# A change to a kernel

A Trainium2 kernel in Tile. Each change is traced through the code before it is run; then its result is given, and at the end why.

## The inputs

From the reference program:

~~~python
kernel_name = 'mk_sandwich_d1_jaxref_r2_320b6b'
_drawn_inputs = setup_inputs
def setup_inputs(seed: int=0):
    np.random.seed(seed)
    _w = jnp.asarray
    def _L0_attn_setup():
        import jax, jax.numpy as jnp
        import numpy as np
        D_MODEL = 512
        NUM_HEADS = 16
        HEAD_DIM = D_MODEL // NUM_HEADS
        ALPHA = 1.0
        key = jax.random.key(seed)
        ks = jax.random.split(key, 9)
        B, T, D = (2, 1024, D_MODEL)
        s = 1.0 / np.sqrt(D)
        inp = {'x': jax.random.normal(ks[0], (B, T, D), dtype=jnp.float32), 'Wq': jax.random.uniform(ks[1], (D, D), jnp.float32, -s, s), 'bq': jax.random.uniform(ks[2], (D,), jnp.float32, -s, s), 'Wk': jax.random.uniform(ks[3], (D, D), jnp.float32, -s, s), 'bk': jax.random.uniform(ks[4], (D,), jnp.float32, -s, s), 'Wv': jax.random.uniform(ks[5], (D, D), jnp.float32, -s, s), 'bv': jax.random.uniform(ks[6], (D,), jnp.float32, -s, s), 'Wo': jax.random.uniform(ks[7], (D, D), jnp.float32, -s, s), 'bo': jax.random.uniform(ks[8], (D,), jnp.float32, -s, s)}
        return inp
    _L0_attn_in = _L0_attn_setup()
    def _L0_ffn_setup():
        import jax, jax.numpy as jnp
        import numpy as np
        IN_FEATURES = 512
        ACT_BITS = 4
        def _hadamard(size: int) -> np.ndarray:
            h = np.array([[1.0]], dtype=np.float64)
            while h.shape[0] < size:
                h = np.block([[h, h], [h, -h]])
            return (h / np.sqrt(size)).astype(np.float32)
        def _quantize_activations(x, bits=ACT_BITS):
            pos = 2 ** (bits - 1) - 1
            neg = 2 ** (bits - 1)
            scale = jnp.clip(jnp.max(jnp.abs(jax.lax.stop_gradient(x)), axis=-1, keepdims=True), 1e-05) / pos
            q = jnp.clip(jnp.round(x / scale), -neg, pos) * scale
            return x + jax.lax.stop_gradient(q - x)
        def _ternary_quantize_ste(w):
            scale = jnp.clip(jnp.mean(jnp.abs(jax.lax.stop_gradient(w)), axis=1, keepdims=True), 1e-05)
            n = w / scale
            tern = jnp.where(n > 0.5, 1.0, jnp.where(n < -0.5, -1.0, 0.0))
            q = tern * scale
            return w + jax.lax.stop_gradient(q - w)
        key = jax.random.key(seed)
        k1, k2 = jax.random.split(key)
        x = jax.random.normal(k1, (8, 4096, IN_FEATURES), dtype=jnp.float32)
        bound = 1.0 / np.sqrt(IN_FEATURES)
        weight = jax.random.uniform(k2, (512, IN_FEATURES), dtype=jnp.float32, minval=-bound, maxval=bound)
        return {'x': x, 'weight': weight}
    _L0_ffn_in = _L0_ffn_setup()
    _d = {'L0_attn_x': _L0_attn_in['x'], 'L0_attn_Wq': _L0_attn_in['Wq'], 'L0_attn_bq': _L0_attn_in['bq'], 'L0_attn_Wk': _L0_attn_in['Wk'], 'L0_attn_bk': _L0_attn_in['bk'], 'L0_attn_Wv': _L0_attn_in['Wv'], 'L0_attn_bv': _L0_attn_in['bv'], 'L0_attn_Wo': _L0_attn_in['Wo'], 'L0_attn_bo': _L0_attn_in['bo'], 'L0_ffn_weight': _L0_ffn_in['weight']}
    _x0 = _d['L0_attn_x']
    _d['L0_attn_x'] = jax.random.normal(jax.random.fold_in(jax.random.key(seed), 1), (8, 1024, 512), dtype=_x0.dtype)
    del _x0
    return _d
def setup_inputs(seed=0):
    import zlib
    import numpy as np
    out = dict(_drawn_inputs(seed))
    spreads = {}
    factors = {}
    for name, (base, spread) in spreads.items():
        noise = np.random.default_rng([zlib.crc32(name.encode()), seed]).standard_normal(out[name].shape)
        drawn = base * np.exp(spread * noise) if base else spread * noise
        out[name] = jnp.asarray(drawn.astype(out[name].dtype))
    for name, factor in factors.items():
        out[name] = (out[name] * factor).astype(out[name].dtype)
    return out
~~~

## The kernel

This version passes the check below. Parts that the changes do not touch are left out, as marked.

~~~python
import math
from contextlib import ExitStack
import concourse.bass as bass
import concourse.tile as tile
from concourse import mybir
from concourse.masks import make_identity
from concourse._compat import with_exitstack
F32 = mybir.dt.float32
BF16 = mybir.dt.bfloat16
I32 = mybir.dt.int32
AF = mybir.ActivationFunctionType
ALU = mybir.AluOpType
AX = mybir.AxisListType
P = 128
B, T, D = 8, 1024, 512
H, HD = 16, 32
KD = D // P
CT = 512
NCHUNK = T // CT
TPC = CT // P
HPG = P // HD
NG = H // HPG
EPS = 1e-5
SCALE_MIN = 1e-5
QPOS = 7.0
MASKED = -3.0e38
ROUND = 12582912.0
ROOT_HD = math.sqrt(HD)
SLACK = 1.01
BAND_LIMIT = 12.5
NORM, REST = 4, 13
@with_exitstack
def sandwich_kernel(
    ctx: ExitStack,
# ... lines 35 to 47 left out
):
    nc = tc.nc
    PSUM = bass.MemoryType.PSUM
    xf = x.rearrange("b t d -> (b t) d")
    of = out.rearrange("b t d -> (b t) d")
    const = ctx.enter_context(tc.tile_pool(name="const", bufs=1))
    ident = const.tile([P, P], F32, name="ident")
    make_identity(nc, ident)
    ident_bf = const.tile([P, P], BF16, name="ident_bf")
    nc.vector.tensor_copy(ident_bf, ident)
    neghalf = const.tile([P, TPC], F32, name="neghalf")
    nc.gpsimd.memset(neghalf, -0.5)
    round_col = const.tile([P, 1], F32, name="round_col")
    nc.gpsimd.memset(round_col, ROUND)
    half1 = const.tile([P, 1], F32, name="half1")
    nc.gpsimd.memset(half1, 0.5)
    ones = const.tile([P, P], F32, name="ones")
    nc.gpsimd.memset(ones, 1.0)
    decay_cols = const.tile([P, 2, 2], F32, name="decay_cols")
    for own in range(2):
        for h in range(2):
            nc.gpsimd.iota(
                decay_cols[:, own, h : h + 1],
                pattern=[[0, 1]],
                base=-(P // 4 + h * P // 2 + (0 if own else P)),
                channel_multiplier=1,
                allow_small_or_imprecise_dtypes=True,
            )
    nc.gpsimd.memset(decay_cols[P // 2 :, 1, 0:1], MASKED)
    head_rows = const.tile([P, HD], BF16, name="head_rows")
# ... lines 78 to 80 left out
    bq_sb = const.tile([P, KD], F32, name="bq_sb")
    bk_sb = const.tile([P, KD], F32, name="bk_sb")
    bvT_sb = const.tile([P, KD], F32, name="bvT_sb")
    had_sb = const.tile([P, P], F32, name="had_sb")
    had0_sb = const.tile([P, P], F32, name="had0_sb")
    bqk_step = const.tile([P, 2, 2], F32, name="bqk_step")
    bo2 = const.tile([P, D], F32, name="bo2")
    allmax = const.tile([P, 1], F32, name="allmax")
    nc.gpsimd.memset(allmax, 0.0)
    ternT = const.tile([P, KD, D], BF16, name="ternT")
    wscale_row = const.tile([P, D], F32, name="wscale_row")
    def rstd_of(small, var, n, name):
        r = small.tile([P, n], F32, tag=f"rstd{n}", name=name)
        nc.gpsimd.tensor_scalar(r, var, EPS, None, ALU.add)
        nc.gpsimd.tensor_tensor(r, r, neghalf[:, :n], ALU.pow)
        return r
    def stats(small, src, name):
        st = small.tile([P, 6], F32, tag="st", name=f"st_{name}")
        mv = small.tile([P, 2], F32, tag="mv", name=f"mv_{name}")
        nc.vector.bn_stats(st, src)
        nc.vector.bn_aggr(mv, st)
        return mv
    def norm_in(pools, row0, xnT, t, name):
        xc = pools.row.tile([P, D], F32, tag="xc", name=f"xc_{name}", bufs=2)
        nc.sync.dma_start(xc, xf[row0, :])
        yield
        mv = stats(pools.small, xc, f"n_{name}")
        r = rstd_of(pools.small, mv[:, 1:2], 1, f"rstd_n_{name}")
        xn = pools.row.tile([P, D], F32, tag="xn", name=f"xn_{name}", bufs=1)
        nmr = pools.small.tile([P, 1], F32, tag="nmr", name=f"nmr_{name}")
        nc.gpsimd.tensor_scalar(nmr, mv[:, 0:1], r, -1.0, ALU.mult, ALU.mult)
        yield
        nc.scalar.activation(xn, xc, AF.Identity, bias=nmr, scale=r)
        yield
        pt = pools.ps_m.tile([P, KD, P], F32, tag="pm", name=f"xnT_ps_{name}")
        for k in range(KD):
            nc.tensor.transpose(pt[:, k, :], xn[:, k * P : (k + 1) * P], ident)
        nc.scalar.copy(xnT[:, :, t * P : (t + 1) * P], pt)
        yield
    def project(pools, name, lhs, rhs):
        ps = pools.ps_m.tile([P, D], F32, tag="pm", name=f"{name}_ps")
        for k in range(KD):
            nc.tensor.matmul(ps, lhs(k), rhs(k), start=(k == 0), stop=(k == KD - 1))
        return ps
    def project_qk(pools, which, w, bias_sb, dst, xnT, o, n):
        osl = slice(o * P, (o + 1) * P)
        ps = project(pools, f"{which}_{n}_{o}", lambda k: w[:, k, osl], lambda k: xnT[:, k, :])
        nc.scalar.activation(dst[:, o, :], ps, AF.Identity, bias=bias_sb[:, o : o + 1])
    def project_v(pools, w, v, xnT, t, n):
        tsl = slice(t * P, (t + 1) * P)
        ps = project(pools, f"v_{n}_{t}", lambda k: xnT[:, k, tsl], lambda k: w[:, k, :])
        nc.scalar.copy(v[:, t, :], ps)
    def rest(pools, n, row0, oT):
        row, small = pools.row, pools.small
        xr = row.tile([P, D], F32, tag="xr", name=f"xr_{n}", bufs=2)
        nc.sync.dma_start(xr, xf[row0, :])
        yield
        ps = project(pools, f"o_{n}", oT, lambda k: wo_sb[:, k, :])
        yield
        y = row.tile([P, D], F32, tag="y", name=f"y_{n}", bufs=1)
        nc.vector.tensor_tensor(y, ps, bo2, ALU.add)
        mva = stats(small, y, f"a_{n}")
        ra = rstd_of(small, mva[:, 1:2], 1, f"rstd_a_{n}")
        ca = small.tile([P, 1], F32, tag="ca", name=f"ca_{n}")
        nc.gpsimd.tensor_scalar(ca, mva[:, 0:1], ra, -1.0, ALU.mult, ALU.mult)
        yield
        x1 = row.tile([P, D], F32, tag="x1", name=f"x1_{n}", bufs=3)
        nc.vector.scalar_tensor_tensor(x1, y, ra, xr, ALU.mult, ALU.add)
        half = D // 2
        u = row.tile([P, D], F32, tag="u", name=f"u_{n}", bufs=1)
        nc.vector.tensor_tensor(u[:, :half], x1[:, :half], x1[:, half:], ALU.add)
        nc.vector.tensor_tensor(u[:, half:], x1[:, :half], x1[:, half:], ALU.subtract)
        u4 = u.rearrange("p (a b c) -> p a b c", a=2, b=2)
        w = row.tile([P, 2, 2, P], F32, tag="w", name=f"w_{n}", bufs=1)
        nc.vector.tensor_tensor(w[:, :, 0, :], u4[:, :, 0, :], u4[:, :, 1, :], ALU.add)
        nc.vector.tensor_tensor(w[:, :, 1, :], u4[:, :, 0, :], u4[:, :, 1, :], ALU.subtract)
        yield
        pt = pools.ps_m.tile([P, KD, P], F32, tag="pm", name=f"wT_ps_{n}")
        for k in range(KD):
            nc.tensor.transpose(pt[:, k, :], w[:, k // 2, k % 2, :], ident)
        wT = row.tile([P, KD, P], F32, tag="wT", name=f"wT_{n}", bufs=1)
        nc.scalar.copy(wT, pt)
        yield
        xh = pools.ps_m.tile([P, D], F32, tag="pm", name=f"h_{n}_ps")
        for k in range(KD):
            nc.tensor.matmul(
                xh[:, k * P : (k + 1) * P],
                wT[:, k, :],
                had_sb if k else had0_sb,
                start=True,
                stop=True,
            )
        sq = row.tile([P, D], BF16, tag="xh2", name=f"xh2_{n}", bufs=1)
        var = small.tile([P, 1], F32, tag="var", name=f"var_{n}")
        nc.scalar.activation(sq, xh, AF.Square, accum_out=var)
        rb = small.tile([P, 1], F32, tag="rstd1", name=f"rstd_b_{n}")
        nc.gpsimd.tensor_scalar(rb, var, 1.0 / D, EPS, ALU.mult, ALU.add)
        nc.gpsimd.tensor_tensor(rb, rb, neghalf[:, :1], ALU.pow)
        yield
        sc = small.tile([P, 1], F32, tag="sc", name=f"sc_{n}")
        nc.vector.tensor_reduce(sc, xh, AX.X, ALU.max, apply_absolute_value=True)
        nc.vector.tensor_scalar(sc, sc, rb, SCALE_MIN, ALU.mult, ALU.max)
        isc = small.tile([P, 1], F32, tag="isc", name=f"isc_{n}")
        nc.vector.reciprocal(isc, sc)
        nc.vector.tensor_scalar(isc, isc, rb, QPOS, ALU.mult, ALU.mult)
        yield
        qf = row.tile([P, D], F32, tag="qf", name=f"qf_{n}", bufs=1)
        nc.scalar.activation(qf, xh, AF.Identity, bias=round_col, scale=isc)
        qi = row.tile([P, D], BF16, tag="qi", name=f"qi_{n}", bufs=1)
        nc.vector.tensor_scalar(qi, qf, ROUND, QPOS, ALU.subtract, ALU.min)
        yield
        pq = pools.ps_m.tile([P, KD, P], BF16, tag="pm", name=f"qiT_ps_{n}")
        for k in range(KD):
            nc.tensor.transpose(pq[:, k, :], qi[:, k * P : (k + 1) * P], ident_bf)
        qiT = row.tile([P, KD, P], BF16, tag="qiT", name=f"qiT_{n}", bufs=1)
        nc.scalar.copy(qiT, pq)
        yield
        acc = project(pools, f"f_{n}", lambda k: qiT[:, k, :], lambda k: ternT[:, k, :])
        yield
        y2 = row.tile([P, D], F32, tag="y2", name=f"y2_{n}", bufs=1)
        nc.vector.scalar_tensor_tensor(y2, acc, sc, wscale_row, ALU.mult, ALU.mult)
        yield
        mvc = stats(small, y2, f"c_{n}")
        rc = rstd_of(small, mvc[:, 1:2], 1, f"rstd_c_{n}")
        cc = small.tile([P, 1], F32, tag="cc", name=f"cc_{n}")
        nc.gpsimd.tensor_scalar(cc, mvc[:, 0:1], rc, -1.0, ALU.mult, ALU.mult)
        nc.gpsimd.tensor_tensor(cc, cc, ca, ALU.add)
        yield
        nc.scalar.activation(y2, y2, AF.Identity, bias=cc, scale=rc)
        nc.gpsimd.tensor_tensor(y2, y2, x1, ALU.add)
        nc.sync.dma_start(of[row0, :], y2)
        yield
    class Pools:
        pass
    class Banks:
        def __init__(self, pool):
            self.pool, self.turn, self.named = pool, 0, None
        def tile(self, shape, dtype, tag, name):
            at, self.named = self.turn if self.named is None else self.named, None
            self.turn = (at + 1) % 3
            return self.pool.tile(shape, dtype, tag=f"{tag}{at}", name=name)
    def band():
        es = ExitStack()
        pools = Pools()
        pools.row = es.enter_context(tc.tile_pool(name="row", bufs=2))
        pools.small = es.enter_context(tc.tile_pool(name="small", bufs=4))
        big = es.enter_context(tc.tile_pool(name="big", bufs=2))
        wts = es.enter_context(tc.tile_pool(name="wts", bufs=1))
        pools.ps_m = Banks(es.enter_context(tc.tile_pool(name="ps_m", bufs=1, space=PSUM)))
        ps_s = es.enter_context(tc.tile_pool(name="ps_s", bufs=1, space=PSUM))
        ps_a = es.enter_context(tc.tile_pool(name="ps_a", bufs=1, space=PSUM))
        small, row = pools.small, pools.row
        class Chunk:
            def __init__(self, at):
                self.at = at
                self.b, self.c = divmod(at, NCHUNK)
                self.n = f"{self.b}_{self.c}"
                self.rests = []
        def norm_tile(ch, t):
            if t == 0:
                ch.xnT = big.tile([P, KD, CT], F32, tag="xnT", name=f"xnT_{ch.n}")
            r0 = ch.b * T + ch.c * CT + t * P
            return norm_in(pools, slice(r0, r0 + P), ch.xnT, t, f"{ch.n}_{t}")
        def norms_of(ch, which, srcs):
            ps = pools.ps_m.tile([P, CT], F32, tag="pm", name=f"n{which}_{ch.n}")
            for g, sq in enumerate(srcs):
                nc.tensor.matmul(
                    ps[g * HD : (g + 1) * HD, :], head_rows, sq, start=True, stop=True
                )
            return ps
        def largest_of(ch, which, ps):
            m = small.tile([P, 1], F32, tag=f"m{which}", name=f"m{which}_{ch.n}")
            nc.vector.tensor_reduce(m, ps, AX.X, ALU.max)
            return m
        def squares(ch, which, src):
            sq = row.tile([P, KD, CT], BF16, tag="sq", name=f"sq{which}_{ch.n}", bufs=1)
            for o in range(0, KD, 2):
                nc.scalar.activation(sq[:, o : o + 2, :], src[:, o : o + 2, :], AF.Square)
            return [sq[:, o, :] for o in range(KD)]
        HB = 2
        HW = HB * P
        class Weight:
            def __init__(self, w, name):
                self.w, self.name = w, name
                self.a11, self.a12 = w[:, :HB, :HW], w[:, HB:, :HW]
                self.a21, self.a22 = w[:, :HB, HW:], w[:, HB:, HW:]
            def combine(self, engine):
                made = []
                for i in (1, 2, 4):
                    made.append(wts.tile([P, HB, HW], F32, name=f"{self.name}_s{i}"))
                s1, s2, s4 = made
                engine.tensor_tensor(s1, self.a21, self.a22, ALU.add)
                engine.tensor_tensor(s2, s1, self.a11, ALU.subtract)
                engine.tensor_tensor(s4, self.a12, s2, ALU.subtract)
                engine.tensor_tensor(self.a21, self.a11, self.a21, ALU.subtract)
                engine.tensor_scalar(self.a22, self.a22, -1.0, None, ALU.mult)
                self.parts = {
                    1: self.a11, 2: self.a12, 3: s4, 4: self.a22, 5: s1, 6: s2, 7: self.a21,
                }
        class Projections:
            ORDER = (1, 2, 6, 7, 5, 4, 3)
            def __init__(self, ch, before):
                self.ch, self.before, self.done, self.undrained = ch, before, 0, []
                ch.qT = big.tile([P, KD, CT], F32, tag="qT", name=f"qT_{ch.n}")
                ch.kT = big.tile([P, KD, CT], F32, tag="kT", name=f"kT_{ch.n}")
                ch.v = big.tile([P, TPC, D], F32, tag="v", name=f"v_{ch.n}")
            def combine(self, which):
                x = self.ch.xnT
                b11, b12 = x[:, :HB, :HW], x[:, :HB, HW:]
                b21, b22 = x[:, HB:, :HW], x[:, HB:, HW:]
                if which == 0:
                    t = big.tile([P, KD, HB, HW], F32, tag="T", name=f"T_{self.ch.n}", bufs=1)
                    self.t = t
                    nc.gpsimd.tensor_tensor(t[:, 0], b12, b11, ALU.subtract)
                    nc.gpsimd.tensor_tensor(t[:, 1], b22, t[:, 0], ALU.subtract)
                    self.parts = {1: b11, 2: b21, 3: b22, 5: t[:, 0], 6: t[:, 1]}
                else:
                    t = self.t
                    nc.gpsimd.tensor_tensor(t[:, 2], b22, b12, ALU.subtract)
                    nc.gpsimd.tensor_tensor(t[:, 3], t[:, 1], b21, ALU.subtract)
                    self.parts.update({7: t[:, 2], 4: t[:, 3]})
            def product(self):
                kind, at = divmod(self.done, len(self.ORDER))
                self.done += 1
                which = self.ORDER[at]
                name = f"{'qkv'[kind]}{which}_{ch.n}"
                w, x = weights[kind].parts[which], self.parts[which]
                ps = pools.ps_m.tile([P, HB, HW], F32, tag="pm", name=f"{name}_ps")
                for o in range(HB):
                    osl = slice(o * P, (o + 1) * P)
                    for i in range(HB):
                        a, b = (x, w) if kind == 2 else (w, x)
                        nc.tensor.matmul(
                            ps[:, o, :], a[:, i, osl], b[:, i, :], start=(i == 0), stop=(i == HB - 1)
                        )
                self.undrained.append((kind, which, ps, name))
            def drain(self):
                ch = self.ch
                kind, which, ps, name = self.undrained.pop(0)
                dst = (ch.qT, ch.kT, ch.v)[kind]
                lo, hi = slice(0, HB), slice(HB, KD)
                left, right = slice(0, HW), slice(HW, 2 * HW)
                c11, c22 = dst[:, lo, left], dst[:, hi, right]
                c12, c21 = dst[:, lo, right], dst[:, hi, left]
                if kind == 2:
                    c12, c21 = c21, c12
                if which == 1:
                    self.u = row.tile([P, HB, HW], F32, tag="u2", name=f"u2_{name}", bufs=2)
                    if kind == 2:
                        nc.scalar.copy(self.u, ps)
                    else:
                        for o in range(HB):
                            nc.scalar.activation(
                                self.u[:, o, :],
                                ps[:, o, :],
                                AF.Identity,
                                bias=(bq_sb, bk_sb)[kind][:, o : o + 1],
                            )
                elif which == 2:
                    nc.vector.tensor_tensor(c11, ps, self.u, ALU.add)
                elif which == 6:
                    nc.vector.tensor_tensor(self.u, ps, self.u, ALU.add)
                elif which == 7:
                    self.u3 = row.tile([P, HB, HW], F32, tag="u3", name=f"u3_{name}", bufs=1)
                    if kind == 2:
                        nc.vector.tensor_tensor(self.u3, ps, self.u, ALU.add)
                    else:
                        for o in range(HB):
                            nc.vector.scalar_tensor_tensor(
                                self.u3[:, o, :],
                                ps[:, o, :],
                                bqk_step[:, kind, o : o + 1],
                                self.u[:, o, :],
                                ALU.add,
                                ALU.add,
                            )
                elif which == 5:
                    nc.vector.tensor_tensor(c22, ps, self.u3, ALU.add)
                    nc.vector.tensor_tensor(self.u, ps, self.u, ALU.add)
                elif which == 4:
                    nc.vector.tensor_tensor(c21, ps, self.u3, ALU.add)
                else:
                    nc.vector.tensor_tensor(c12, ps, self.u, ALU.add)
            def square(self):
                ch = self.ch
                self.sq = squares(ch, "k", ch.kT) if self.done >= 14 else squares(ch, "q", ch.qT)
            def bound(self):
                self.which = "q" if self.done < 14 else "k"
                self.norms = norms_of(self.ch, self.which, self.sq)
            def largest(self):
                if self.which == "q":
                    self.ch.mq = largest_of(self.ch, "q", self.norms)
                else:
                    self.ch.mk = largest_of(self.ch, "k", self.norms)
                    self.multiply()
            def multiply(self):
                ch, before = self.ch, self.before
                if ch.c:
                    mk = small.tile([P, 1], F32, tag="mkb", name=f"mkb_{ch.n}")
                    nc.vector.tensor_tensor(mk, ch.mk, before.mk, ALU.max)
                    mb = small.tile([P, 1], F32, tag="mb", name=f"mb_{ch.n}")
                    nc.vector.tensor_tensor(mb, ch.mq, before.mq, ALU.max)
                    nc.vector.tensor_tensor(mb, mb, mk, ALU.mult)
                    nc.vector.tensor_tensor(allmax, allmax, mb, ALU.max)
                else:
                    mk = ch.mk
                m2 = small.tile([P, 1], F32, tag="m2", name=f"m2_{ch.n}")
                nc.vector.tensor_tensor(m2, ch.mq, mk, ALU.mult)
                self.diag = diagonal(m2, ch.n)
            def shift(self):
                ch = self.ch
                shift = small.tile([P, 1], F32, tag="shift", name=f"shift_{ch.n}")
                nc.gpsimd.tensor_tensor(shift, spread_max(self.diag, ch.n), half1, ALU.pow)
                nc.gpsimd.tensor_scalar(shift, shift, -SLACK, -0.5, ALU.mult, ALU.add)
                nc.gpsimd.tensor_scalar(shift, shift, ROUND, None, ALU.add)
                nc.gpsimd.tensor_scalar(shift, shift, ROUND, None, ALU.subtract)
                ch.bias = small.tile([P, 2, 2], F32, tag="bias", name=f"bias_{ch.n}")
                nc.gpsimd.tensor_scalar(ch.bias, decay_cols, shift, None, ALU.add)
        def diagonal(col, n):
            diag = row.tile([P, P], F32, tag="diag", name=f"diag_{n}", bufs=1)
            nc.vector.tensor_scalar(diag, ident, col, None, ALU.mult)
            return diag
        def spread_max(diag, n):
            ps = pools.ps_m.tile([P, P], F32, tag="pm", name=f"m_ps_{n}")
            nc.tensor.matmul(ps, ones, diag, start=True, stop=True)
            m = small.tile([P, 1], F32, tag="spread", name=f"spread_{n}")
            nc.vector.tensor_reduce(m, ps, AX.X, ALU.max)
            return m
        class Unit:
            def __init__(self, ch, before, u):
                self.ch, self.before = ch, before
                self.half, self.g = divmod(u, NG)
                self.oT = ch.oT[self.half]
                self.n = f"{ch.n}_{self.half}_{self.g}"
                self.first = ch.c == 0 and self.half == 0
            def keys(self, which):
                m = 2 * self.half + which
                return (self.before, TPC - 1) if m < 0 else (self.ch, m)
            PARTS = ((0, 0, 2 * P, P), (-1, 0, P, 0), (1, P, P, 3 * P))
            def parts(self):
                return [p for p in self.PARTS if not (self.first and p[0] < 0)]
            def scores(self):
                ch, g = self.ch, self.g
                q0 = 2 * self.half * P
                s = ps_s.tile([P, HPG, 4 * P], F32, tag="s", name=f"s_{self.n}")
                for which, qc, w, sc in self.parts():
                    kc, at = self.keys(which)
                    for hh in range(HPG):
                        hsl = slice(hh * HD, (hh + 1) * HD)
                        nc.tensor.matmul(
                            s[:, hh, sc : sc + w],
                            kc.kT[hsl, g, at * P : (at + 1) * P],
                            ch.qT[hsl, g, q0 + qc : q0 + qc + w],
                            start=True,
                            stop=True,
                        )
                pr = big.tile([P, HPG, 2, 2, P], F32, tag="pr", name=f"pr_{self.n}")
                s5 = s.rearrange("p h (r o c) -> p h r o c", r=2, o=2)
                for own in range(2):
                    r0 = 1 if self.first and not own else 0
                    for h in range(2):
                        cols = slice(h * P // 2, (h + 1) * P // 2)
                        nc.scalar.activation(
                            pr[:, :, r0:, own, cols],
                            s5[:, :, r0:, own, cols],
                            AF.Exp,
                            bias=ch.bias[:, own, h : h + 1],
                        )
                self.pr = pr
            def mask(self):
                own = self.pr[:, :, :, 1, :]
                nc.gpsimd.affine_select(
                    out=own,
                    in_=own,
                    compare_op=ALU.is_ge,
                    fill=0.0,
                    base=0,
                    pattern=[[0, HPG], [0, 2], [1, P]],
                    channel_multiplier=-1,
                )
            def add_keys(self):
                self.both = big.tile([P, HPG, 2, P], F32, tag="both", name=f"both_{self.n}", bufs=1)
                pr, r0 = self.pr, 1 if self.first else 0
                nc.gpsimd.tensor_tensor(
                    self.both[:, :, r0:], pr[:, :, r0:, 0, :], pr[:, :, r0:, 1, :], ALU.add
                )
                if self.first:
                    nc.gpsimd.tensor_copy(self.both[:, :, 0], pr[:, :, 0, 1, :])
            def values(self):
                av = ps_a.tile([P, 2, 2 * P], F32, tag="av", name=f"av_{self.n}")
                pr = self.pr.rearrange("p h r o c -> p h (r o c)")
                parts = self.parts()
                for at_part, (which, qc, w, sc) in enumerate(parts):
                    kc, at = self.keys(which)
                    for hh in range(HPG):
                        h = self.g * HPG + hh
                        nc.tensor.matmul(
                            av[hh * HD : (hh + 1) * HD, 0, qc : qc + w],
                            kc.v[:, at, h * HD : (h + 1) * HD],
                            pr[:, hh, sc : sc + w],
                            start=(at_part == 0),
                            stop=(at_part == len(parts) - 1),
                            skip_group_check=True,
                        )
                for hh in range(HPG):
                    nc.tensor.matmul(
                        av[hh * HD : (hh + 1) * HD, 1, :],
                        ones[:, :HD],
                        self.both[:, hh].rearrange("p r c -> p (r c)"),
                        start=True,
                        stop=True,
                        skip_group_check=True,
                    )
                self.av = av
            def divide(self):
                av = self.av
                nblk = 2 * P // HD
                st = row.tile([P, nblk, HD], F32, tag="st", name=f"sumT_{self.n}", bufs=1)
                nc.vector.transpose(st.rearrange("p b c -> p (b c)"), av[:, 1, :])
                rc = small.tile([P, nblk], F32, tag="rc", name=f"rc_{self.n}")
                nc.vector.reciprocal(rc, st[:, :, 0])
                rn = row.tile([P, nblk, HD], F32, tag="rn", name=f"rn_{self.n}", bufs=1)
                nc.vector.transpose(rn, rc.unsqueeze(2).to_broadcast([P, nblk, HD]))
                nc.vector.tensor_tensor(
                    self.oT[:, self.g, :], av[:, 0, :], rn.rearrange("p b c -> p (b c)"), ALU.mult
                )
        chunks = [Chunk(at) for at in range(B * NCHUNK)]
        def start_rest(ch, t):
            half, tt = divmod(t, 2)
            oT = ch.oT[half]
            r0 = ch.b * T + ch.c * CT + t * P
            return rest(
                pools,
                f"{ch.n}_{t}",
                slice(r0, r0 + P),
                lambda k: oT[:, k, tt * P : (tt + 1) * P],
            )
        x0 = big.tile([P, TPC, D], F32, tag="pr", name="x0")
        for t in range(TPC):
            nc.sync.dma_start(x0[:, t, :], xf[t * P : (t + 1) * P, :])
        ahead_norms = [norm_tile(chunks[1], t) for t in range(TPC)]
        for g in ahead_norms[:3]:
            next(g)
        wq_sb, wk_sb, wv_sb, wf_sb = load_weights(wts, big)
        weights = [Weight(w, n) for w, n in ((wq_sb, "wq"), (wk_sb, "wk"), (wv_sb, "wv"))]
        ch = chunks[0]
        ch.xnT = big.tile([P, KD, CT], F32, tag="xnT", name=f"xnT_{ch.n}")
        mv = small.tile([P, TPC, 2], F32, tag="mv4", name="mv_x0", bufs=1)
        for t in range(TPC):
            st = small.tile([P, 6], F32, tag="st", name=f"st_x0_{t}")
# ... lines 531 to 533 left out
        for t in range(TPC):
            xn = row.tile([P, D], F32, tag="xn", name=f"xn_{ch.n}_{t}", bufs=1)
# ... lines 536 to 538 left out
            pt = pools.ps_m.tile([P, KD, P], F32, tag="pm", name=f"xnT_ps_{ch.n}_{t}")
            for k in range(KD):
                nc.tensor.transpose(pt[:, k, :], xn[:, k * P : (k + 1) * P], ident)
            nc.scalar.copy(ch.xnT[:, :, t * P : (t + 1) * P], pt)
        first = Projections(ch, None)
        prep = prepare(pools, wf_sb)
        transposing = None
        for i in range(3 * KD):
            if i in (1, 3, 5, 7):
                transposing = ahead_norms.pop(0)
                for _ in range(3 if i == 7 else 2):
                    next(transposing)
            which, o = divmod(i, KD)
            if which == 0:
                project_qk(pools, "k", wk_sb, bk_sb, ch.kT, ch.xnT, o, ch.n)
            elif which == 1:
                project_qk(pools, "q", wq_sb, bq_sb, ch.qT, ch.xnT, o, ch.n)
            else:
                project_v(pools, wv_sb, ch.v, ch.xnT, o, ch.n)
            if i == 1:
# ... lines 559 to 561 left out
            if i == KD - 1:
                weights[1].combine(nc.gpsimd)
                sqk = squares(ch, "k", ch.kT)
            elif i == KD:
                ch.mk = largest_of(ch, "k", norms_of(ch, "k", sqk))
            elif i == 2 * KD - 1:
                weights[0].combine(nc.gpsimd)
                first.sq = squares(ch, "q", ch.qT)
            elif i == 2 * KD:
                ch.mq = largest_of(ch, "q", norms_of(ch, "q", first.sq))
                first.multiply()
            elif i == 2 * KD + 1:
                first.shift()
            if i in (2, 4, 6, 8):
                next(transposing)
            if i >= 2 * KD - 1:
                next(prep)
        for _ in prep:
            pass
        def steps(gen, count):
            for _ in range(count):
                if gen is not None:
                    next(gen)
        def products(proj, count):
            for _ in range(count):
                if proj:
                    proj.product()
        def drains(proj, count):
            for _ in range(count):
                if proj:
                    proj.drain()
        def ahead(gens):
            held = None
            for g in gens:
                next(g)
                if held:
                    yield held
                held = g
            yield held
            while True:
                yield None
        norms_due = ahead(norm_tile(ch, t) for ch in chunks[2:] for t in range(TPC))
        rests_due = ahead(start_rest(ch, t) for ch in chunks for t in range(TPC))
        def bank(at):
            pools.ps_m.named = at
        held, one, two = 0, 1, 2
        unit = None
        rest_a = rest_b = None
        for at, ch in enumerate(chunks):
            before = chunks[at - 1] if ch.c else None
            nxt = chunks[at + 1] if at + 1 < len(chunks) else None
            proj = Projections(nxt, ch if nxt.c else None) if nxt else None
            ch.oT = [
                big.tile([P, NG, 2 * P], F32, tag="oT", name=f"oT_{ch.n}_{half}")
                for half in range(2)
            ]
            for u in range(0, 2 * NG, 2):
                new = Unit(ch, before, u)
                new.scores()
                if proj and u == 0:
                    proj.combine(0)
                if unit:
                    unit.values()
                    unit.divide()
                unit = new
                steps(rest_a, 1)
                if proj and u >= 4:
                    proj.square()
                unit.mask()
                unit.add_keys()
                bank(one)
                products(proj, 1)
                drains(proj, 1)
                norm = next(norms_due)
                steps(norm, 1)
                bank(two)
                products(proj, 1)
                drains(proj, 1)
                rest_b = rest_a
                bank(held)
                steps(rest_b, 1)
                steps(norm, 1)
                rest_a = next(rests_due) if at or u >= 4 else None
                bank(one)
                steps(rest_a, 1)
                bank(two)
                steps(rest_b, 1)
                steps(rest_a, 1)
                if proj and u == 0:
                    proj.combine(1)
                if proj and u >= 4:
                    bank(held)
                    proj.bound()
                if at == 0 and u == 0:
                    weights[2].combine(nc.vector)
                new = Unit(ch, before, u + 1)
                new.scores()
                unit.values()
                if u >= 4:
                    held, one, two = one, two, held
                bank(held)
                products(proj, 1)
                steps(rest_b, 1)
                if proj and u >= 4:
                    proj.largest()
                new.mask()
                steps(rest_a, 1)
                drains(proj, 1)
                steps(rest_b, 1)
                new.add_keys()
                unit.divide()
                unit = new
                bank(one)
                steps(norm, 1)
                bank(two)
                products(proj, 1)
                drains(proj, 1)
                if u == 6:
                    bank(held)
                    steps(rest_a, 1)
                    bank(one)
                    products(proj, 1)
                    bank(two)
                    if proj:
                        proj.shift()
                    drains(proj, 1)
                    bank(held)
                    products(proj, 1)
                    drains(proj, 1)
                    bank(two)
                    held, two = two, held
                else:
                    bank(one)
                    steps(rest_a, 1)
                    bank(held)
                    products(proj, 1)
                    drains(proj, 1)
                    bank(one)
                    held, one, two = one, two, held
                steps(rest_a, 1)
                steps(rest_b, 1)
                steps(rest_a, 1)
            if at == len(chunks) - 2:
                okm = spread_max(diagonal(allmax, "all"), "all")
                nc.vector.tensor_scalar(ok, okm, (BAND_LIMIT / SLACK) ** 2, None, ALU.is_le)
        unit.values()
        unit.divide()
        tails = {"r": rest_a, "a": next(rests_due), "b": next(rests_due)}
        for which in "rrarbarrabraabaabbababaabbabbb":
            next(tails[which])
        es.close()
    def general():
        es = ExitStack()
        pools = Pools()
        pools.row = es.enter_context(tc.tile_pool(name="g_row", bufs=2))
        pools.small = es.enter_context(tc.tile_pool(name="g_small", bufs=4))
        big = es.enter_context(tc.tile_pool(name="g_big", bufs=2))
        pools.ps_m = es.enter_context(tc.tile_pool(name="g_ps_m", bufs=3, space=PSUM))
        ps_s = es.enter_context(tc.tile_pool(name="g_ps_s", bufs=2, space=PSUM))
        ps_a = es.enter_context(tc.tile_pool(name="g_ps_a", bufs=1, space=PSUM))
        small, row = pools.small, pools.row
        gw = es.enter_context(tc.tile_pool(name="g_w", bufs=1))
# ... lines 724 to 727 left out
        decay = big.tile([P, T], F32, name="decay", bufs=1)
# ... lines 729 to 744 left out
        def attention(ib, qT, kTs, vs):
# ... lines 746 to 748 left out
            sums = small.tile([P, H], F32, tag="sums", name=f"g_sums_{ib}")
            av = ps_a.tile([P, NG, P], F32, tag="av", name=f"g_av_{ib}")
            for g in range(NG):
                prs = []
                mx = small.tile([P, HPG], F32, tag="mx", name=f"g_mx_{ib}_{g}")
                for hh in range(HPG):
                    hsl = slice(hh * HD, (hh + 1) * HD)
                    s = ps_s.tile([P, T], F32, tag="s", name=f"g_s_{ib}_{g}_{hh}")
# ... lines 757 to 765 left out
                    pr = row.tile([P, T], F32, tag="pr", name=f"g_pr_{ib}_{g}_{hh}", bufs=5)
                    prs.append(pr)
                    nc.vector.tensor_tensor_reduce(
# ... lines 769 to 774 left out
                        op1=ALU.max,
                        accum_out=mx[:, hh : hh + 1],
                    )
                nc.vector.tensor_scalar(mx, mx, -1.0, None, ALU.mult)
                for hh in range(HPG):
                    h = g * HPG + hh
                    nc.scalar.activation(
# ... lines 782 to 784 left out
                        bias=mx[:, hh : hh + 1],
                        accum_out=sums[:, h : h + 1],
                    )
                for jb in range(nb):
                    pt = pools.ps_m.tile([P, HPG, P], F32, tag="pm", name=f"g_pT_ps_{ib}_{g}_{jb}")
                    for hh in range(HPG):
                        nc.tensor.transpose(pt[:, hh, :], prs[hh][:, jb * P : (jb + 1) * P], ident)
                    prT = row.tile([P, HPG, P], F32, tag="prT", name=f"g_prT_{ib}_{g}_{jb}", bufs=3)
# ... lines 793 to 803 left out
            rsw = row.tile([P, H, HD], F32, tag="rsw", name=f"g_rsw_{ib}", bufs=1)
            nc.vector.tensor_copy(rsw, sums.unsqueeze(2).to_broadcast([P, H, HD]))
            rp = pools.ps_m.tile([P, NG, P], F32, tag="pm", name=f"g_rp_{ib}")
# ... lines 807 to 814 left out
            rn = row.tile([P, NG, P], F32, tag="rn", name=f"g_rn_{ib}", bufs=1)
            nc.scalar.copy(rn, rp)
            oT = row.tile([P, NG, P], F32, tag="oT", name=f"g_oT_{ib}", bufs=2)
            nc.vector.tensor_tensor(oT, av, rn, ALU.mult)
            return oT
        with tc.For_i(0, B, 1) as b:
            kTs, vs = [], []
            for c in range(NCHUNK):
                n = f"g_{c}"
                xnT = big.tile([P, KD, CT], F32, tag="xnT", name=f"xnT_{n}", bufs=1)
# ... lines 825 to 828 left out
                qT = big.tile([P, KD, CT], F32, tag="qT", name=f"qT_{n}", bufs=1)
                kT = big.tile([P, KD, CT], F32, tag="kT", name=f"kT_{n}")
                v = big.tile([P, TPC, D], F32, tag="v", name=f"v_{n}")
# ... lines 832 to 846 left out
    def load_weight(w, name, dma, pool, tag=None):
        s = pool.tile([P, KD, D], F32, name=name, **({"tag": tag} if tag else {}))
        for k in range(KD):
            dma.dma_start(s[:, k, :], w[k * P : (k + 1) * P, :])
        return s
    wo_sb = const.tile([P, KD, D], F32, name="wo_sb")
    def load_weights(wts, big):
        wk_sb = load_weight(wkT, "wk_sb", nc.scalar, wts)
        nc.scalar.dma_start(bk_sb, bk)
# ... lines 856 to 865 left out
    def prepare_q(wq_sb, bias=True):
        for k in range(KD):
            nc.scalar.mul(wq_sb[:, k, :], wq_sb[:, k, :], 1.0 / ROOT_HD)
        if bias:
            nc.gpsimd.tensor_scalar(bq_sb, bq_sb, 1.0 / ROOT_HD, None, ALU.mult)
    def prepare(pools, wf_sb):
        row, w = pools.row, wf_sb
        ws = const.tile([P, KD], F32, name="wscale")
        nc.vector.tensor_reduce(ws, w, AX.X, ALU.add, apply_absolute_value=True)
        nc.vector.tensor_scalar(ws, ws, 1.0 / D, SCALE_MIN, ALU.mult, ALU.max)
        hi = const.tile([P, KD], F32, name="wscale_hi")
        lo = const.tile([P, KD], F32, name="wscale_lo")
        nc.vector.tensor_scalar(hi, ws, 0.5, None, ALU.mult)
        nc.vector.tensor_scalar(lo, ws, -0.5, None, ALU.mult)
        diag = row.tile([P, KD, P], F32, tag="u", name="wdiag", bufs=1)
        terns = []
        for k in range(KD):
            below = row.tile([P, D], F32, tag="y", name=f"below_{k}", bufs=1)
            nc.vector.tensor_scalar(below, w[:, k, :], lo[:, k : k + 1], None, ALU.is_lt)
            tern = row.tile([P, D], BF16, tag=("qi", "qiT")[k % 2], name=f"tern_{k}", bufs=1)
# ... lines 886 to 892 left out
            if k % 2:
                yield
                for kk in (k - 1, k):
                    pt = pools.ps_m.tile([P, KD, P], BF16, tag="pm", name=f"ternT_ps_{kk}")
# ... lines 897 to 902 left out
        pr = pools.ps_m.tile([P, D], F32, tag="pm", name="wscale_ps")
        nc.tensor.matmul(pr, ones, diag.rearrange("p k q -> p (k q)"), start=True, stop=True)
        nc.vector.tensor_copy(wscale_row, pr)
        bvw = row.tile([P, KD, P], F32, tag="wT", name="bvw", bufs=1)
# ... lines 907 to 911 left out
    ok = const.tile([P, 1], I32, name="ok")
# ... lines 913 to 917 left out
def _hadamard(size):
    import numpy as np
    h = np.array([[1.0]], dtype=np.float64)
    while h.shape[0] < size:
        h = np.block([[h, h], [h, -h]])
    return (h / np.sqrt(size)).astype(np.float32)
def kernel(**inputs):
# ... lines 925 to 943 left out
    for name, a in given.items():
        a = np.ascontiguousarray(a)
        arrays[f"in_{name}"] = a
        args.append(
            nc.dram_tensor(f"in_{name}", a.shape, mybir.dt.from_np(a.dtype), kind="ExternalInput").ap()
        )
    args.append(nc.dram_tensor("out_0", (B, T, D), F32, kind="ExternalOutput").ap())
# ... lines 951 to 955 left out
~~~

## The check

Each version is built for the chip and then run in the instruction-level simulator with its race detector on. The run must end, and the outputs must be finite and agree with the reference within bounds. A version can fail by a data race, a semaphore race, a deadlock, NaN or inf, wrong values, a read of memory that it has not written, or a refusal by the build. The simulator fills memory that was never written with NaN and refuses most reads of bytes that still belong to an earlier tile. Tile gives a tile its slot at its first write; tiles of one tag take their slots in the order in which the code first writes them, while other ready work may be reordered; a deadlock over slots is found when the kernel is built. The race detector takes semaphore waits and drains, with what follows from them, as order. Queue order serves between TensorE's matmuls and transposes, except in the row-tile case below; on another engine it does not order a compute instruction's write after an earlier compute instruction's read, whatever the distance. It also counts as data races, when nothing orders them, two engines on one PSUM bank and 32-partition quadrant, reads included; two matmuls from different row tiles of one tiling mode into one bank and quadrant; and two Pool instructions in which different Q7 cores both read or both write the same 16 partitions, the cores being counted from each operand's start partition. A wait on an engine's compute instruction covers its earlier compute instructions. Most reads of SBUF or PSUM bytes last written under another tensor's name are refused, padding included.

## Change 1, to the kernel above

~~~diff
--- before.py
+++ after.py
@@ -28,7 +28,7 @@
 ROOT_HD = math.sqrt(HD)
 SLACK = 1.01
 BAND_LIMIT = 12.5
-NORM, REST = 4, 13
+NORM, REST = 4, 14
 @with_exitstack
 def sandwich_kernel(
     ctx: ExitStack,
@@ -170,21 +170,21 @@
                 start=True,
                 stop=True,
             )
-        sq = row.tile([P, D], BF16, tag="xh2", name=f"xh2_{n}", bufs=1)
+        qf = row.tile([P, D], F32, tag="qf", name=f"qf_{n}", bufs=1)
         var = small.tile([P, 1], F32, tag="var", name=f"var_{n}")
-        nc.scalar.activation(sq, xh, AF.Square, accum_out=var)
+        nc.scalar.activation(qf, xh, AF.Square, accum_out=var)
         rb = small.tile([P, 1], F32, tag="rstd1", name=f"rstd_b_{n}")
         nc.gpsimd.tensor_scalar(rb, var, 1.0 / D, EPS, ALU.mult, ALU.add)
         nc.gpsimd.tensor_tensor(rb, rb, neghalf[:, :1], ALU.pow)
         yield
         sc = small.tile([P, 1], F32, tag="sc", name=f"sc_{n}")
         nc.vector.tensor_reduce(sc, xh, AX.X, ALU.max, apply_absolute_value=True)
+        yield
         nc.vector.tensor_scalar(sc, sc, rb, SCALE_MIN, ALU.mult, ALU.max)
         isc = small.tile([P, 1], F32, tag="isc", name=f"isc_{n}")
         nc.vector.reciprocal(isc, sc)
         nc.vector.tensor_scalar(isc, isc, rb, QPOS, ALU.mult, ALU.mult)
         yield
-        qf = row.tile([P, D], F32, tag="qf", name=f"qf_{n}", bufs=1)
         nc.scalar.activation(qf, xh, AF.Identity, bias=round_col, scale=isc)
         qi = row.tile([P, D], BF16, tag="qi", name=f"qi_{n}", bufs=1)
         nc.vector.tensor_scalar(qi, qf, ROUND, QPOS, ALU.subtract, ALU.min)
@@ -197,7 +197,7 @@
         yield
         acc = project(pools, f"f_{n}", lambda k: qiT[:, k, :], lambda k: ternT[:, k, :])
         yield
-        y2 = row.tile([P, D], F32, tag="y2", name=f"y2_{n}", bufs=1)
+        y2 = row.tile([P, D], F32, tag="y2", name=f"y2_{n}", bufs=2)
         nc.vector.scalar_tensor_tensor(y2, acc, sc, wscale_row, ALU.mult, ALU.mult)
         yield
         mvc = stats(small, y2, f"c_{n}")
@@ -458,10 +458,10 @@
                     pattern=[[0, HPG], [0, 2], [1, P]],
                     channel_multiplier=-1,
                 )
-            def add_keys(self):
+            def add_keys(self, engine=nc.gpsimd):
                 self.both = big.tile([P, HPG, 2, P], F32, tag="both", name=f"both_{self.n}", bufs=1)
                 pr, r0 = self.pr, 1 if self.first else 0
-                nc.gpsimd.tensor_tensor(
+                engine.tensor_tensor(
                     self.both[:, :, r0:], pr[:, :, r0:, 0, :], pr[:, :, r0:, 1, :], ALU.add
                 )
                 if self.first:
@@ -582,14 +582,6 @@
             for _ in range(count):
                 if gen is not None:
                     next(gen)
-        def products(proj, count):
-            for _ in range(count):
-                if proj:
-                    proj.product()
-        def drains(proj, count):
-            for _ in range(count):
-                if proj:
-                    proj.drain()
         def ahead(gens):
             held = None
             for g in gens:
@@ -607,10 +599,10 @@
         held, one, two = 0, 1, 2
         unit = None
         rest_a = rest_b = None
-        for at, ch in enumerate(chunks):
+        for at, ch in enumerate(chunks[:-1]):
             before = chunks[at - 1] if ch.c else None
-            nxt = chunks[at + 1] if at + 1 < len(chunks) else None
-            proj = Projections(nxt, ch if nxt.c else None) if nxt else None
+            nxt = chunks[at + 1]
+            proj = Projections(nxt, ch if nxt.c else None)
             ch.oT = [
                 big.tile([P, NG, 2 * P], F32, tag="oT", name=f"oT_{ch.n}_{half}")
                 for half in range(2)
@@ -618,25 +610,25 @@
             for u in range(0, 2 * NG, 2):
                 new = Unit(ch, before, u)
                 new.scores()
-                if proj and u == 0:
+                if u == 0:
                     proj.combine(0)
                 if unit:
                     unit.values()
                     unit.divide()
                 unit = new
                 steps(rest_a, 1)
-                if proj and u >= 4:
+                if u >= 4:
                     proj.square()
                 unit.mask()
                 unit.add_keys()
                 bank(one)
-                products(proj, 1)
-                drains(proj, 1)
+                proj.product()
+                proj.drain()
                 norm = next(norms_due)
                 steps(norm, 1)
                 bank(two)
-                products(proj, 1)
-                drains(proj, 1)
+                proj.product()
+                proj.drain()
                 rest_b = rest_a
                 bank(held)
                 steps(rest_b, 1)
@@ -647,9 +639,9 @@
                 bank(two)
                 steps(rest_b, 1)
                 steps(rest_a, 1)
-                if proj and u == 0:
+                if u == 0:
                     proj.combine(1)
-                if proj and u >= 4:
+                if u >= 4:
                     bank(held)
                     proj.bound()
                 if at == 0 and u == 0:
@@ -660,13 +652,13 @@
                 if u >= 4:
                     held, one, two = one, two, held
                 bank(held)
-                products(proj, 1)
+                proj.product()
                 steps(rest_b, 1)
-                if proj and u >= 4:
+                if u >= 4:
                     proj.largest()
                 new.mask()
                 steps(rest_a, 1)
-                drains(proj, 1)
+                proj.drain()
                 steps(rest_b, 1)
                 new.add_keys()
                 unit.divide()
@@ -674,41 +666,108 @@
                 bank(one)
                 steps(norm, 1)
                 bank(two)
-                products(proj, 1)
-                drains(proj, 1)
+                proj.product()
+                proj.drain()
                 if u == 6:
                     bank(held)
                     steps(rest_a, 1)
                     bank(one)
-                    products(proj, 1)
+                    proj.product()
                     bank(two)
-                    if proj:
-                        proj.shift()
-                    drains(proj, 1)
+                    proj.shift()
+                    proj.drain()
                     bank(held)
-                    products(proj, 1)
-                    drains(proj, 1)
+                    proj.product()
+                    proj.drain()
                     bank(two)
                     held, two = two, held
                 else:
                     bank(one)
                     steps(rest_a, 1)
                     bank(held)
-                    products(proj, 1)
-                    drains(proj, 1)
+                    proj.product()
+                    proj.drain()
                     bank(one)
                     held, one, two = one, two, held
                 steps(rest_a, 1)
                 steps(rest_b, 1)
-                steps(rest_a, 1)
-            if at == len(chunks) - 2:
+                steps(rest_a, 2)
+        ch, before = chunks[-1], chunks[-2]
+        ch.oT = [
+            big.tile([P, NG, 2 * P], F32, tag="oT", name=f"oT_{ch.n}_{half}") for half in range(2)
+        ]
+        new = Unit(ch, before, 0)
+        new.scores()
+        unit.values()
+        unit.divide()
+        unit = new
+        steps(rest_a, 1)
+        unit.mask()
+        unit.add_keys()
+        rest_b, rest_a = rest_a, next(rests_due)
+        bank(held)
+        steps(rest_b, 1)
+        bank(one)
+        steps(rest_a, 1)
+        bank(two)
+        steps(rest_b, 1)
+        steps(rest_a, 1)
+        new = Unit(ch, before, 1)
+        new.scores()
+        unit.values()
+        steps(rest_b, 1)
+        new.mask()
+        new.add_keys()
+        unit.divide()
+        unit = new
+        for u in range(2, 2 * NG, 2):
+            late, rest_b, rest_a = rest_b, rest_a, next(rests_due)
+            steps(rest_b, 1)
+            new = Unit(ch, before, u)
+            new.scores()
+            unit.values()
+            unit.divide()
+            unit = new
+            unit.mask()
+            bank(held)
+            steps(rest_b, 1)
+            bank(one)
+            steps(rest_b, 2)
+            steps(late, 1)
+            steps(rest_b, 1)
+            new = Unit(ch, before, u + 1)
+            new.scores()
+            bank(two)
+            steps(rest_a, 1)
+            unit.add_keys(nc.vector)
+            steps(rest_b, 1)
+            new.mask()
+            steps(late, 1)
+            bank(held)
+            steps(rest_b, 1)
+            unit.values()
+            steps(rest_a, 1)
+            new.add_keys()
+            unit.divide()
+            unit = new
+            bank(one)
+            steps(rest_b, 2)
+            if u == 4:
+                bank(held)
                 okm = spread_max(diagonal(allmax, "all"), "all")
                 nc.vector.tensor_scalar(ok, okm, (BAND_LIMIT / SLACK) ** 2, None, ALU.is_le)
+            one, two = two, one
+        late, rest_b, rest_a = rest_b, rest_a, next(rests_due)
+        rest_c = next(rests_due)
+        tails = {"l": late, "b": rest_b, "a": rest_a, "c": rest_c}
+        steps(rest_b, 1)
         unit.values()
         unit.divide()
-        tails = {"r": rest_a, "a": next(rests_due), "b": next(rests_due)}
-        for which in "rrarbarrabraabaabbababaabbabbb":
-            next(tails[which])
+        order = "b0 b1 b l b a2 b l b0 a b1 c0 b a b c a2 a1 a c a b c0 c2 a c c a0 a1 c a c0 a c2 c a c c"
+        for step in order.split():
+            if step[1:]:
+                bank((held, one, two)[int(step[1:])])
+            next(tails[step[0]])
         es.close()
     def general():
         es = ExitStack()
~~~

### Trace

1. The hunks in order.
- `REST` 13 to 14: a step count.
- `rest`: tag `xh2` (BF16, 1 KiB) goes. `qf` (F32, `bufs=1`) is first written by the Square. One `yield` is added after the `tensor_reduce` into `sc`. `y2` gets `bufs=2`.
- `add_keys` takes an engine.
- `products` and `drains` go; their calls become direct ones.
- The main loop runs over `chunks[:-1]` and drops the `if proj` tests; its last `rest_a` call is `steps(rest_a, 2)`.
- The last chunk is written out, with the `ok` computation at `u == 4`.
- The tail becomes a list of steps with bank digits.

2. Stages of `rest`, by call: s1 `xr`; s2 `ps`; s3 `y`, `ca`; s4 `x1`, `w`; s5 `wT_ps`; s6 `xh`, Square; s7 reduce; s8 `isc`; s9 Identity and `qi`; s10 `pq`; s11 `acc`; s12 `y2`; s13 `cc`; s14 store. That is 14 yields, matching `REST`. Banks are taken at s2, s5, s6, s10 and s11. Values stay in a bank over s2–s3, s6–s9 and s11–s12.

3. Does the main loop spend 14 calls per rest? `ahead` makes s1. As `rest_a` it gets seven (s2 to s8), the next top call is s9, and as `rest_b` it gets five (s10 to s14). The bank names fall right: `bank(held)` at s10, `bank(two)` at s11, `bank(one)` at s2. For `u != 6`, s5 takes `one`, and the second `bank(one)` serves s6, after which `held` names that bank. At `u == 6`, s5 takes `held`, s6 takes `two`, and the swap makes it `held`. `xh` is then read at s9 before the next `bank(held)` tile. The added stage uses no bank, so the rotation stands.

4. Does any `bank` name leak to a wrong tile? At `at = 14`, `norms_due` has run out (56 tiles were used at chunks 0 to 13), so `steps(norm, 1)` does nothing; the pending `bank(one)` is overwritten by `bank(two)` before `proj.product()`. No leak.

5. The written-out chunk. On entry `rest_a` is c14 t1 at s8.
- Entry: s9; then s10 in `held`, t2's s2 in `one`, t1's s11 in `two`, t2's s3, t1's s12.
- `u = 2`: late = t1 (s12), b = t2 (s3), a = t3 (s1). b s4, s5 `held`, s6 `one`, s7; late s13; b s8; a s2 `two`; b s9; late s14; b s10 `held`; a s3; b s11 `one`, s12; swap.
- `u = 4` and `u = 6` repeat with b = c14 t3, then c15 t0.
- `ps` in `two` has been read at s3 before the swapped `one` takes the next `xh`; `acc` in old `one` is read at s12 before it serves the next s2.
- The `spread_max` at `u == 4` takes `held` after `pq` was copied. `allmax` got its last update in chunk 14's loop at `u = 6`, in `multiply`. The value is complete.

6. The attention units. c15 t0 projects at `u = 4`, after Unit 3's `divide` higher in that trip; c15 t2 projects in the tail after Unit 7's `divide`. `both` has one slot: Unit 2's sum follows Unit 1's `values`, and Unit 3's `new.add_keys()` follows Unit 2's `values`. `pr` has two slots: Unit 3's `scores` follows Unit 1's `values`. `av` is divided before each next `values`. The vector-engine sum has SBUF operands on equal partitions, and each pair of outer free dims collapses (512 = 2·256); Tile orders it after the Pool mask.

7. The tail list, with b = c15 t1 at s4, a = t2 at s1, c = t3 at s1, l = t0 at s12.
- b: s5 `held`, s6 `one`, s7; l s13; b s8; a s2 `two`; b s9; l s14; b s10 `held`; a s3; b s11 `one`; c s2 `held`; b s12; a s4; b s13; c s3.
- a s5 `two`, s6 `one`, s7; c s4; a s8; b s14; c s5 `held`; c s6 `two`; a s9; c s7, s8.
- a s10 `held`, s11 `one`; c s9; a s12; c s10 `held`; a s13; c s11 `two`; c s12; a s14; c s13, s14.
Every generator ends at s14 and no bank is rewritten before its reader in code order.

8. One slot is crossed: c's s6 writes `qf` before a's s9, yet `qf` has `bufs=1`. Does this deadlock? c's Square must wait for a's `qf`, released after a's `qi`. a's Identity needs `xh` in `one`, `isc` from s8 and its own existing `qf`; `qi` needs b's `qi`, transposed at b's s10. None of these needs c's Square, nor any `xh` of c in `two`. Ready work may pass the waiting Square, so there is no cycle. The start of `band` has the same shape: three `next(g)` on `xc` with two slots, freed by later code.

9. The same question for the others.
- `xr` (2): at `u = 2` the look-ahead load waits for b's s4, the next rest line; s4 does not need that load.
- `x1` (3): b, a and c are live together, with late stored before a's s4.
- `y2` (2): c s12 precedes a s14, so two are live, which fits.
- `y`, `w`, `wT`, `qi`, `qiT` (1): each is read before the next rest's write in every sequence above.
- `ca`, `sc` (4): at most four rests exist.

10. Is the double write of `qf` ordered? The Identity waits on `isc`, from `rb` on Pool, from `var`, which the Square itself produces. The chain closes it. The Square's values in `qf` are never read.

11. Space, since `y2` adds 2048 bytes and `xh2` gives back 1024. Printed tiles in bytes per partition:
- const 18752 plus about 13 small tiles at 32, 416: 19168.
- `wts`: 3·8192 + 9·2048 = 43008.
- `big`: five 16384 pairs, `T` 8192, `both` 4096, `oT` 8192: 102400.
- `row`: `xc` 4096, `xn` 2048, `xr` 4096, `y` 2048, `x1` 6144, `u` 2048, `w` 2048, `wT` 2048, `qf` 2048, `qi` 1024, `qiT` 1024, `y2` 4096, `sq` 4096, `u2` 4096, `u3` 2048, `diag` 512, `st` 1024, `rn` 1024: 45568.
- `small`: 18 tags · 4 · 32 + 32 = 2336.
Sum 212480, against about 208 KiB = 212992, the usable size that the Trainium skill's SBUF page gives. A few hundred bytes remain. Lines left out may add a small tag (128 bytes each) or two, and where `wf_sb` lives is not printed. The sum fits on the printed lines, but narrowly.

12. `general` also drives `rest`; its step lines are left out, and the constant raised to 14 matches the new yield count.

13. Weighing: no fault is established. The riskiest new access is c's Square into the single `qf` slot, closed by the independence of a's s9; the narrow space sum is the other doubt. The forecast is a pass.

Verdict before the run: it passes the check (chance of passing: 77 in 100).

### Result

The version deadlocked.

~~~text
DeadlockException: Deadlock detected!
Tile qf_7_1_3_14966 (needed by I-14968, InstActivation from kernel.py::175) is waiting for a slot of tag 'qf' of pool 'row' (bufs=1); all of that tag's slots are held by qf_7_1_2_14931.
If the tiles on a line above must be live at the same time, raise bufs= for their tag or give some of them another tag.
  line 1010, in kernel: with tile.TileContext(nc) as tc:
~~~

## Trying a fix

The message puts I-14968, the activation that first writes qf_7_1_3, behind qf_7_1_2, which holds the only `qf` slot. In the tail list these are c and a. The fragment `c0 c2 a` issues c's sixth stage, its Square, before a's ninth, the Identity and `qi` that end a's `qf`. Step 8 let that Identity pass the waiting Square; both are ScalarE work, and the refusal speaks against that, so it is likely held behind it. The change lengthened the tile's life by moving its first write to the Square, and wrote this order. A repair can run a's ninth stage before c's sixth. A second slot adds 2048 bytes where only a few hundred remain, so the order is mended. Every other printed sixth stage already follows the previous rest's ninth.

~~~diff
--- before.py
+++ after.py
@@ -764,5 +764,5 @@
         unit.values()
         unit.divide()
-        order = "b0 b1 b l b a2 b l b0 a b1 c0 b a b c a2 a1 a c a b c0 c2 a c c a0 a1 c a c0 a c2 c a c c"
+        order = "b0 b1 b l b a2 b l b0 a b1 c0 b a b c a2 a1 a c a b c0 a c2 c c a0 a1 c a c0 a c2 c a c c"
         for step in order.split():
             if step[1:]:
~~~

With `c0 a c2`, a's `qi` is issued before c's Square, so the slot frees without later work. The ninth stage takes no bank and `c2` still names its own; call counts, space and the other single-slot tags stay as they were. Each `wT`, `qi` and `y2` pair remains within its slots. What remains is a fault hidden by the early stop, such as the narrow space sum or a race in the rewritten chunk. A pass is likely. Chance of passing: 86 in 100.

The patched version passed the check.

The pass confirms that putting `a` before `c2` removes this deadlock and that no other fault the check finds lay behind it; the patched version was not run on a chip. For the check the patch cures the fault. It gives up only the one place by which `c`'s sixth stage was issued ahead of `a`'s ninth. The run does not show why ordering could not let the Identity pass.

## Why change 1 failed

The rule, from the check and the message: a tile takes its slot at its first write and keeps it until its last access, so with `bufs=1` a second first write has to wait for the first tile's last reader. Before the change the Square wrote a separate `xh2` scratch and `qf` was allocated next to the Identity, so its life lay within one stage.

On a chip. The build stops while the instructions are being ordered, so no program exists and nothing reaches a chip.

The trace in hindsight. Step 8 went wrong. It found the exact crossing, "c's s6 writes `qf` before a's s9, yet `qf` has `bufs=1`", and closed it with "Ready work may pass the waiting Square, so there is no cycle". It reasoned on data dependences alone; that the waiting Square and the Identity that the release needs share an engine, whose written order `tc.manual_schedule` keeps, was not weighed.

Its comparison with `xc` was also weak. There the waiting instruction is `nc.sync.dma_start`, and the releasing reads run on other engines. The `xr` look-ahead of step 9 is likewise a load waiting for a vector instruction, and it remains in the patched version, which passed. In the tail both the waiting Square and the Identity are `nc.scalar.activation`; the last reader, the instruction that writes `qi`, is on the vector engine.

The step list itself was replayed rightly in step 7, so the two open `qf` tiles were in plain view. Step 13 repeated the error of step 8 when it called the crossing "closed by the independence of a's s9".

To carry over. When a change moves a tile's first write or reorders the steps of interleaved generators, replay the step list for each tag and look for a first write that comes while earlier tiles, not yet at their last access, hold all of the tag's `bufs` slots. Where the engine has to issue its instructions in the order written (as inside `tc.manual_schedule`), treat the crossing as a likely deadlock when the waiting write and an instruction that the release needs are on one engine, even if no data links them.
